# Projection matmuls regrouped into interleaved 64-row halves of two products at a time, with the PE wait padding set to zero

A Trainium2 kernel in raw Bass, reviewed for correctness before it was run.

## The reference

~~~python
import numpy as np
import jax
import jax.numpy as jnp
def _softmax(x, axis=-1):
    return jax.nn.softmax(x, axis=axis)
def _gelu(x):
    return jax.nn.gelu(x, approximate=True)
def _silu(x):
    return jax.nn.silu(x)
def _sigmoid(x):
    return jax.nn.sigmoid(x)
def _layernorm(x, axis=-1, eps=1e-05):
    m = jnp.mean(x, axis=axis, keepdims=True)
    v = jnp.var(x, axis=axis, keepdims=True)
    return (x - m) / jnp.sqrt(v + eps)
def _scatter_add(tgt, idx, src, axis=0):
    return tgt.at[idx].add(src)
def _segment_sum(src, seg, n):
    return jax.ops.segment_sum(src, seg, n)
kernel_name = 'mk_rec_standalone_d1_rec_r8_cd14e1'
def setup_inputs(seed: int=0):
    np.random.seed(seed)
    _w = jnp.asarray
    def _rec_inputs():
        import jax
        import jax.numpy as jnp
        _rk = jax.random.key(seed)
        r_F = -7.10856e-05 + 0.999911 * jax.random.normal(jax.random.fold_in(_rk, 1), (2048, 64, 128), jnp.float32)
        return r_F
    r_F = _rec_inputs()
    def _L0_rec_setup():
        import jax, jax.numpy as jnp
        import numpy as np
        B, NF, D = (1024, 64, 128)
        key = jax.random.key(seed)
        k1, k2, k3, k4 = jax.random.split(key, 4)
        F = jax.random.normal(k1, (B, NF, D), dtype=jnp.float32)
        W = jax.random.normal(k2, (NF, NF, D), dtype=jnp.float32) * 0.05
        K_w = jax.random.normal(k3, (D, D), dtype=jnp.float32) * (1.0 / np.sqrt(D))
        Q_w = jax.random.normal(k4, (D, D), dtype=jnp.float32) * (1.0 / np.sqrt(D))
        return {'F': F, 'W': W, 'K_w': K_w, 'Q_w': Q_w}
    _L0_rec_all = _L0_rec_setup()
    _L0_rec_in = {k: v for k, v in _L0_rec_all.items() if k in ('W', 'K_w', 'Q_w')}
    del _L0_rec_all
    return {'r_F': r_F, 'L0_rec_W': _L0_rec_in['W'], 'L0_rec_K_w': _L0_rec_in['K_w'], 'L0_rec_Q_w': _L0_rec_in['Q_w']}
def reference(r_F, L0_rec_W, L0_rec_K_w, L0_rec_Q_w):
    import jax
    import jax.numpy as jnp
    def _L0_rec_ref(F, W, K_w, Q_w):
        import jax, jax.numpy as jnp
        import numpy as np
        B, NF, D = (1024, 64, 128)
        Kf = jnp.einsum('bjd,ed->bje', F, K_w)
        S = jnp.einsum('bid,bjd->bij', F, Kf)
        out = jnp.einsum('bij,ijd->bid', S, W)
        out = out + jnp.einsum('bid,ed->bie', F, Q_w)
        return out
    y = _L0_rec_ref(r_F, L0_rec_W, L0_rec_K_w, L0_rec_Q_w)
    return y
_drawn_inputs = setup_inputs
def setup_inputs(seed=0):
    import zlib
    import numpy as np
    out = dict(_drawn_inputs(seed))
    spreads = {}
    factors = {}
    for name, (base, spread) in spreads.items():
        noise = np.random.default_rng([zlib.crc32(name.encode()), seed]).standard_normal(out[name].shape)
        drawn = base * np.exp(spread * noise) if base else spread * noise
        out[name] = jnp.asarray(drawn.astype(out[name].dtype))
    for name, factor in factors.items():
        out[name] = (out[name] * factor).astype(out[name].dtype)
    return out
~~~

## The kernel before

This version passed the check below.

~~~python
from contextlib import ExitStack
import concourse.bass as bass
from concourse import mybir
F32 = mybir.dt.float32
F32R = mybir.dt.float32r
ALU = mybir.AluOpType
COPY = mybir.ActivationFunctionType.Copy
P = 128
D = 128
N = 64
B = 2048
TILES = B // P
UNITS = 8
UB = P // UNITS
TOK = UB * N
KP = UB // 2
HALF = N // 2
IR = HALF // UNITS
BANK = 512
CK = BANK // (2 * N)
CHUNKS = UNITS * TOK // BANK
FIRST = 4
PIECES = FIRST * TOK // BANK
PAIRS = UNITS // 2
RING = 6
SPLIT = 3
OBUF = 5
WARM = 7
LATE = 2
FILL = {2: 58}
FILL.update((t, 108) for t in range(3, TILES - 1))
FILL[TILES - 1] = 132
BOTH = [v for v in range(FIRST, TILES * UNITS) if v in (4, 5) or v >= UNITS and v % UNITS in (0, 4, 6)]
def build(nc, f_0, f_t, k_t, q_t, w, out):
    with ExitStack() as ctx:
        def sbuf(name, shape, dt=F32):
            return ctx.enter_context(nc.sbuf_tensor(name, shape, dt))
        def psum(name, shape):
            return ctx.enter_context(nc.psum_tensor(name, shape, F32))
        def sem(name):
            return ctx.enter_context(nc.semaphore(name))
        f_ring = sbuf("f_ring", [D, RING, 2, KP, 2, N])
        f_hi = sbuf("f_hi", [D, SPLIT, TOK], F32R)
        f_lo = sbuf("f_lo", [D, SPLIT, TOK], F32R)
        kf = sbuf("kf", [D, UNITS, KP, 2, N])
        s_t = sbuf("s_t", [P, HALF, P])
        w_sb = sbuf("w_sb", [P, HALF, D])
        q_out = sbuf("q_out", [D, 2, N, P])
        o_sb = sbuf("o_sb", [D, OBUF, 2, IR * P])
        k_raw, q_raw = s_t[:, 0, :], s_t[:, 1, :]
        k_hi = sbuf("k_hi", [D, D], F32R)
        k_lo = sbuf("k_lo", [D, D], F32R)
        q_hi = sbuf("q_hi", [D, D], F32R)
        q_lo = sbuf("q_lo", [D, D], F32R)
        zeros = f_hi[:, 2, 0:P]
        ps = psum("ps", [P, 8, BANK])
        f_half = [sem(f"f_half{n}") for n in range(4)]
        f_first = [sem(f"f_first{n}") for n in range(PIECES)]
        f_in = [sem(f"f_in{n}") for n in range(RING)]
        k_in, q_in, w_in = sem("k_in"), sem("q_in"), sem("w_in")
        o_stored = [sem(f"o_stored{n}") for n in range(OBUF)]
        zeros_done = sem("zeros_done")
        khi_done, klo_done = sem("khi_done"), sem("klo_done")
        qhi_done, qlo_done = sem("qhi_done"), sem("qlo_done")
        fhi_first, fhi_dve, flo_first = sem("fhi_first"), sem("fhi_dve"), sem("flo_first")
        fhi_done, flo_done = sem("fhi_done"), sem("flo_done")
        k_done, kf_copied = sem("k_done"), sem("kf_copied")
        q_done, q_copied = sem("q_done"), sem("q_copied")
        s_done, s_copied, s_copied_act = sem("s_done"), sem("s_copied"), sem("s_copied_act")
        o_done, out_done, out_half = sem("o_done"), sem("out_done"), sem("out_half")
        def q_bank(c):
            late = c - (TILES * CHUNKS - LATE)
            return ps[:, 4 + late if late >= 0 else (2 * c + 1) % 8, :]
        def wait(eng, semaphore, count):
            if count > 0:
                eng.wait_ge(semaphore, count)
        def f_cols(c):
            return f_ring[:, c // 4, c // 2 % 2, c % 2 * CK:(c % 2 + 1) * CK, :, :].rearrange("d k h i -> d (k h i)")
        def f_half_cols(h):
            return f_ring[:, 0, 0, h * (CK // 2):(h + 1) * (CK // 2), :, :].rearrange("d k h i -> d (k h i)")
        def half_cols(h):
            return slice(h * (BANK // 2), (h + 1) * (BANK // 2))
        def piece_cols(c):
            return slice(c % 2 * BANK, (c % 2 + 1) * BANK)
        def f_unit(v):
            return f_ring[:, v // 2 % RING, v % 2, :, :, :].rearrange("d k h i -> d (k h i)")
        def f_loads(v):
            return v // 2 // RING + (1 if v // 2 % RING >= 2 else 0)
        def scores_of(p):
            return ps[:, 2 * p:2 * p + 2, :].rearrange("p e (k s m) -> p s m (e k)", k=KP, s=2)
        def same_cols(p):
            return slice(2 * p * KP, 2 * (p + 1) * KP)
        def cross_cols(p):
            return slice(N + 2 * p * KP, N + 2 * (p + 1) * KP)
        def scores_of_unit(e):
            return ps[:, e, :].rearrange("p (k s m) -> p s m k", k=KP, s=2)
        def same_unit(e):
            return slice(e * KP, (e + 1) * KP)
        def cross_unit(e):
            return slice(N + e * KP, N + (e + 1) * KP)
        lower, upper = slice(0, N), slice(N, P)
        block = ctx.enter_context(nc.Block())
        @block.sync
        def _(sp):
            def load_half(h):
                sp.dma_start(f_half_cols(h), f_0[h // 2, :, half_cols(h % 2)]).then_inc(f_half[h], 16)
            def load_first(c):
                sp.dma_start(f_cols(c), f_0[c, :, :]).then_inc(f_first[c], 16)
            def load_f(p):
                sp.dma_start(f_ring[:, p % RING, :, :, :, :].rearrange("d u k h i -> d (u k h i)"),
                             f_t[p, :, :]).then_inc(f_in[p % RING], 16)
            def store(t, k):
                n = t * UNITS + k
                sp.wait_ge(out_done, n + 1)
                sp.dma_start(out[t, k, :, :],
                             o_sb[:, n % OBUF, :, :].rearrange("d s n -> d (s n)")).then_inc(o_stored[n % OBUF], 16)
            load_half(0)
            load_half(1)
            load_half(3)
            for c in range(2, PIECES):
                load_first(c)
            for p in range(2, RING):
                load_f(p)
            sp.dma_start(w_sb[:, :, :].rearrange("j m d -> j (m d)"), w).then_inc(w_in, 16)
            for t in range(TILES):
                if t >= 1:
                    for k in range(4, UNITS):
                        store(t - 1, k)
                if t < TILES - 1:
                    for k in range(4):
                        store(t, k)
            t = TILES - 1
            slot = t * UNITS % OBUF
            sp.wait_ge(out_half, 1)
            sp.dma_start(out[t, 0, :, 0:IR * P], o_sb[:, slot, 0, :]).then_inc(o_stored[slot], 16)
            sp.wait_ge(out_done, t * UNITS + 1)
            sp.dma_start(out[t, 0, :, IR * P:2 * IR * P], o_sb[:, slot, 1, :]).then_inc(o_stored[slot], 16)
            for k in range(1, UNITS):
                store(t, k)
            for n in range(OBUF):
                uses = len(range(n, TILES * UNITS, OBUF)) + (1 if n == slot else 0)
                sp.wait_ge(o_stored[n], 16 * uses)
        @block.scalar
        def _(act):
            def split_half(h):
                act.wait_ge(f_half[h], 16)
                nc.scalar.activation(f_hi[:, 0, half_cols(h)], f_half_cols(h), COPY).then_inc(fhi_first, 1)
            def split_first(c):
                act.wait_ge(f_first[c], 16)
                wait(act, q_done, 2 * (c // 2 - SPLIT) + 2)
                nc.scalar.activation(f_hi[:, c // 2 % SPLIT, piece_cols(c)], f_cols(c), COPY).then_inc(fhi_first, 1)
            def split_f(v):
                if v >= TILES * UNITS:
                    return
                act.wait_ge(f_in[v // 2 % RING], 16 * f_loads(v))
                act.wait_ge(q_done, 2 * (v - SPLIT) + 2)
                nc.scalar.activation(f_hi[:, v % SPLIT, :], f_unit(v), COPY).then_inc(fhi_done, 1)
            def copy_kf(t, c):
                act.wait_ge(k_done, t * CHUNKS + c + 1)
                nc.scalar.activation(kf[:, c // 2, c % 2 * CK:(c % 2 + 1) * CK, :, :].rearrange("d k h i -> d (k h i)"),
                                     ps[:, 2 * c % 8, :], COPY).then_inc(kf_copied, 1)
            def copy_q(t, c):
                act.wait_ge(q_done, t * CHUNKS + c + 1)
                if c == 0:
                    wait(act, out_done, (t - 1) * UNITS)
                at = c * CK
                nc.scalar.activation(
                    q_out[:, t % 2, :, :].rearrange("d i (h b) -> d i h b", h=2)[:, :, :, at:at + CK],
                    q_bank(t * CHUNKS + c).rearrange("d (k h i) -> d i h k", k=CK, h=2),
                    COPY).then_inc(q_copied, 1)
            def copy_s(t, p):
                act.wait_ge(s_done, t * UNITS + 2 * p + 2)
                src, same, cross = scores_of(p), same_cols(p), cross_cols(p)
                nc.scalar.activation(s_t[:, :, same], src[:, 0, :, :], COPY)
                nc.scalar.activation(s_t[upper, :, cross], src[lower, 1, :, :], COPY)
                nc.scalar.activation(s_t[lower, :, cross], src[upper, 1, :, :], COPY).then_inc(s_copied_act, 1)
            def load_next(t, j):
                p = t * PAIRS + j + RING
                if p < TILES * PAIRS:
                    act.wait_ge(s_done, t * UNITS + 2 * j + 2)
                    act.dma_start(f_ring[:, p % RING, :, :, :, :].rearrange("d u k h i -> d (u k h i)"),
                                  f_t[p, :, :]).then_inc(f_in[p % RING], 16)
            act.dma_start(k_raw, k_t).then_inc(k_in, 16)
            act.dma_start(q_raw, q_t).then_inc(q_in, 16)
            act.dma_start(f_half_cols(2), f_0[1, :, half_cols(0)]).then_inc(f_half[2], 16)
            act.wait_ge(k_in, 16)
            nc.scalar.activation(k_hi[:, :], k_raw, COPY).then_inc(khi_done, 1)
            split_half(0)
            split_half(1)
            act.wait_ge(q_in, 16)
            nc.scalar.activation(q_hi[:, :], q_raw, COPY).then_inc(qhi_done, 1)
            split_half(2)
            split_half(3)
            copy_kf(0, 0)
            copy_q(0, 0)
            split_first(3)
            copy_kf(0, 1)
            copy_q(0, 1)
            copy_kf(0, 2)
            split_first(5)
            copy_q(0, 2)
            copy_kf(0, 3)
            copy_q(0, 3)
            split_first(7)
            for c in range(4, CHUNKS):
                copy_kf(0, c)
                copy_q(0, c)
                if c == 7:
                    split_f(6)
                if c == 9:
                    split_f(7)
                if c == 13:
                    split_f(9)
            split_f(10)
            for t in range(1, TILES):
                copy_s(t - 1, 1)
                copy_s(t - 1, 3)
                load_next(t - 1, 0)
                for c in range(CHUNKS):
                    copy_kf(t, c)
                    if t < TILES - 1 or c < CHUNKS - LATE:
                        copy_q(t, c)
                    if c in (3, 7, 11):
                        load_next(t - 1, c // 4 + 1)
                    if c % 4 == 1:
                        split_f(t * UNITS + 3 + c // 2)
                split_f((t + 1) * UNITS + 2)
            t, e = TILES - 1, UNITS - 1
            copy_s(t, 1)
            copy_s(t, 2)
            act.wait_ge(s_done, t * UNITS + e + 1)
            src, same, cross = scores_of_unit(e), same_unit(e), cross_unit(e)
            nc.scalar.activation(s_t[:, :, same], src[:, 0, :, :], COPY)
            nc.scalar.activation(s_t[upper, :, cross], src[lower, 1, :, :], COPY)
            nc.scalar.activation(s_t[lower, :, cross], src[upper, 1, :, :], COPY).then_inc(s_copied_act, 1)
            for c in range(CHUNKS - LATE, CHUNKS):
                copy_q(t, c)
        @block.vector
        def _(dve):
            def low_half(h):
                dve.wait_ge(fhi_first, h + 1)
                nc.vector.tensor_tensor(f_lo[:, 0, half_cols(h)], f_half_cols(h), f_hi[:, 0, half_cols(h)].bitcast(F32),
                                        ALU.subtract).then_inc(flo_first, 1)
            def low_piece(c):
                slot, cols = c // 2 % SPLIT, piece_cols(c)
                nc.vector.tensor_tensor(f_lo[:, slot, cols], f_cols(c), f_hi[:, slot, cols].bitcast(F32),
                                        ALU.subtract).then_inc(flo_first, 1)
            def low_first(c):
                dve.wait_ge(fhi_first, (c + 7) // 2)
                low_piece(c)
            def both_first(c):
                dve.wait_ge(f_first[c], 16)
                wait(dve, q_done, 2 * (c // 2 - SPLIT) + 2)
                if c == 4:
                    dve.wait_ge(k_done, 1)
                nc.vector.tensor_copy(f_hi[:, c // 2 % SPLIT, piece_cols(c)], f_cols(c)).then_inc(fhi_dve, 1)
                dve.wait_ge(fhi_dve, c // 2)
                low_piece(c)
            def low_unit(v):
                nc.vector.tensor_tensor(f_lo[:, v % SPLIT, :], f_unit(v), f_hi[:, v % SPLIT, :].bitcast(F32),
                                        ALU.subtract).then_inc(flo_done, 1)
            def low_f(v):
                if v >= TILES * UNITS:
                    return
                dve.wait_ge(fhi_done, sum(1 for x in range(FIRST, v + 1) if x not in BOTH))
                low_unit(v)
            def both_f(v):
                if v >= TILES * UNITS:
                    return
                dve.wait_ge(f_in[v // 2 % RING], 16 * f_loads(v))
                dve.wait_ge(q_done, 2 * (v - SPLIT) + 2)
                nc.vector.tensor_copy(f_hi[:, v % SPLIT, :], f_unit(v)).then_inc(fhi_dve, 1)
                dve.wait_ge(fhi_dve, 3 + sum(1 for x in BOTH if x <= v))
                low_unit(v)
            def copy_s(t, p):
                dve.wait_ge(s_done, t * UNITS + 2 * p + 2)
                src, same, cross = scores_of(p), same_cols(p), cross_cols(p)
                nc.vector.tensor_copy(s_t[:, :, same], src[:, 0, :, :])
                nc.vector.tensor_copy(s_t[upper, :, cross], src[lower, 1, :, :])
                nc.vector.tensor_copy(s_t[lower, :, cross], src[upper, 1, :, :]).then_inc(s_copied, 1)
            def sum_out(t, k):
                n = t * UNITS + k
                dve.wait_ge(o_done, n + 1)
                if k == 0:
                    dve.wait_ge(q_copied, (t + 1) * CHUNKS)
                again = 1 if n - OBUF == (TILES - 1) * UNITS else 0
                wait(dve, o_stored[n % OBUF], (n // OBUF + again) * 16)
                bank = 2 * k % 8
                nc.vector.tensor_tensor(
                    o_sb[:, n % OBUF, :, :], ps[:, bank:bank + 2, :],
                    q_out[:, t % 2, :, :].rearrange("d (s m) b -> d s (m b)", s=2)[:, :, k * IR * P:(k + 1) * IR * P],
                    ALU.add).then_inc(out_done, 1)
            def half_sum(k, half):
                t, bank = TILES - 1, 2 * k % 8
                n = t * UNITS + k
                return nc.vector.tensor_tensor(
                    o_sb[:, n % OBUF, half, :], ps[:, bank + half, :],
                    q_out[:, t % 2, half * HALF + k * IR:half * HALF + (k + 1) * IR, :].rearrange("d m b -> d (m b)"),
                    ALU.add)
            nc.vector.memset(zeros.bitcast(F32), 0.0).then_inc(zeros_done, 1)
            dve.wait_ge(khi_done, 1)
            nc.vector.tensor_tensor(k_lo[:, :], k_raw, k_hi[:, :].bitcast(F32),
                                    ALU.subtract).then_inc(klo_done, 1)
            low_half(0)
            low_half(1)
            dve.wait_ge(qhi_done, 1)
            nc.vector.tensor_tensor(q_lo[:, :], q_raw, q_hi[:, :].bitcast(F32),
                                    ALU.subtract).then_inc(qlo_done, 1)
            low_half(2)
            low_half(3)
            for c in range(2, PIECES, 2):
                both_first(c)
                low_first(c + 1)
            both_f(4)
            both_f(5)
            low_f(6)
            low_f(7)
            both_f(8)
            low_f(9)
            for t in range(TILES - 1):
                v = (t + 1) * UNITS
                copy_s(t, 0)
                low_f(v + 2)
                copy_s(t, 2)
                low_f(v + 3)
                both_f(v + 4)
                low_f(v + 5)
                both_f(v + 6)
                low_f(v + 7)
                both_f(v + 8)
                low_f(v + 9)
                for k in range(UNITS):
                    sum_out(t, k)
            t = TILES - 1
            copy_s(t, 0)
            e = UNITS - 2
            dve.wait_ge(s_done, t * UNITS + e + 1)
            src, same, cross = scores_of_unit(e), same_unit(e), cross_unit(e)
            nc.vector.tensor_copy(s_t[:, :, same], src[:, 0, :, :])
            nc.vector.tensor_copy(s_t[upper, :, cross], src[lower, 1, :, :])
            nc.vector.tensor_copy(s_t[lower, :, cross], src[upper, 1, :, :]).then_inc(s_copied, 1)
            n = t * UNITS
            dve.wait_ge(o_done, n + 1)
            dve.wait_ge(q_copied, TILES * CHUNKS)
            dve.wait_ge(o_stored[n % OBUF], n // OBUF * 16)
            half_sum(0, 0).then_inc(out_half, 1)
            half_sum(0, 1).then_inc(out_done, 1)
            for k in range(1, UNITS):
                sum_out(t, k)
        @block.tensor
        def _(pe):
            def three(dst, w_hi, w_lo, hi, lo):
                nc.tensor.matmul(dst, w_hi[:, :], hi, start=True, stop=False)
                nc.tensor.matmul(dst, w_hi[:, :], lo, start=False, stop=False)
                return nc.tensor.matmul(dst, w_lo[:, :], hi, start=False, stop=True)
            def k_product(c):
                three(ps[:, 2 * c % 8, :], k_hi, k_lo, f_hi[:, c // 2 % SPLIT, piece_cols(c)],
                      f_lo[:, c // 2 % SPLIT, piece_cols(c)]).then_inc(k_done, 1)
            def q_product(c):
                three(q_bank(c), q_hi, q_lo, f_hi[:, c // 2 % SPLIT, piece_cols(c)],
                      f_lo[:, c // 2 % SPLIT, piece_cols(c)]).then_inc(q_done, 1)
            def k_halves(c):
                for h in range(2 * c, 2 * c + 2):
                    dst, cols = ps[:, 2 * c, half_cols(h % 2)], half_cols(h)
                    pe.wait_ge(fhi_first, h + 1)
                    nc.tensor.matmul(dst, k_hi[:, :], f_hi[:, 0, cols], start=True, stop=False)
                    pe.wait_ge(klo_done, 1)
                    nc.tensor.matmul(dst, k_lo[:, :], f_hi[:, 0, cols], start=False, stop=False)
                    pe.wait_ge(flo_first, h + 1)
                    ins = nc.tensor.matmul(dst, k_hi[:, :], f_lo[:, 0, cols], start=False, stop=True)
                ins.then_inc(k_done, 1)
            def project(t):
                for c in range(CHUNKS):
                    n = t * CHUNKS + c
                    if n < 2:
                        k_halves(n)
                        if n == 0:
                            pe.wait_ge(qlo_done, 1)
                        q_product(n)
                        continue
                    if n < PIECES:
                        pe.wait_ge(flo_first, n + 3)
                    elif n % 2 == 0:
                        pe.wait_ge(flo_done, n // 2 - FIRST + 1)
                    if c >= 4:
                        pe.wait_ge(kf_copied, n - 3)
                    elif t >= 1:
                        pe.wait_ge(s_copied_act if c % 2 else s_copied, (t - 1) * 2 + c // 2 + 1)
                    k_product(n)
                    if c >= 4:
                        pe.wait_ge(q_copied, n - 3)
                    if t < TILES - 1 or c < CHUNKS - LATE:
                        q_product(n)
                    for x in range(FILL.get(t, 0) * c // CHUNKS, FILL.get(t, 0) * (c + 1) // CHUNKS):
                        pe.wait_ge(zeros_done, 1)
            def scores(t, e):
                v = t * UNITS + e
                for k in range(KP):
                    for h in range(2):
                        rows = f_ring[:, v // 2 % RING, v % 2, k, h, :].rearrange("d (s m) -> d s m", s=2)
                        if h:
                            rows = rows[:, ::-1, :]
                        ins = nc.tensor.matmul(ps[h * N:(h + 1) * N, e, k * N:(k + 1) * N],
                                               kf[:, e, k, h, :], rows, start=True, stop=True)
                ins.then_inc(s_done, 1)
            def scores_tile(t):
                for e in range(UNITS):
                    if t == 0:
                        pe.wait_ge(kf_copied, max(2 * e + 2, 13 + e // 2))
                        if e % 2:
                            pe.wait_ge(q_copied, 13 + e // 2)
                    elif e % 2 == 0:
                        pe.wait_ge(out_done, (t - 1) * UNITS + 5 + e // 2)
                    scores(t, e)
            def row_block(t, k):
                bank = 2 * k % 8
                for x in range(IR):
                    m = k * IR + x
                    for s in range(2):
                        half = slice(s * N, (s + 1) * N)
                        cols = s_t[half, m, :].rearrange("p (h b) -> p h b", h=2)
                        if s:
                            cols = cols[:, ::-1, :]
                        ins = nc.tensor.matmul(ps[:, bank + s, x * P:(x + 1) * P], w_sb[half, m, :], cols,
                                               start=True, stop=True)
                ins.then_inc(o_done, 1)
            def rows_tile(t):
                if t == 0:
                    pe.wait_ge(w_in, 16)
                if t == TILES - 1:
                    pe.wait_ge(s_copied_act, 2 * t + 2)
                    for c in range(CHUNKS - LATE, CHUNKS):
                        q_product(t * CHUNKS + c)
                    pe.wait_ge(s_copied, 2 * t + 2)
                    pe.wait_ge(s_copied_act, 2 * t + 3)
                for k in range(UNITS):
                    if k >= 4:
                        pe.wait_ge(out_done, t * UNITS + k - 3)
                    elif t < TILES - 1:
                        pe.wait_ge(kf_copied, (t + 1) * CHUNKS + 13 + k)
                        pe.wait_ge(q_copied, min((t + 1) * CHUNKS + 13 + k, TILES * CHUNKS - LATE))
                    elif k == 2:
                        pe.wait_ge(q_copied, TILES * CHUNKS)
                    row_block(t, k)
            pe.wait_ge(zeros_done, 1)
            for n in range(WARM):
                nc.tensor.matmul(ps[:, 0, :], zeros, zeros.unsqueeze(1).broadcast_to([D, BANK // P, P]), start=True, stop=True)
            project(0)
            for t in range(TILES):
                scores_tile(t)
                if t < TILES - 1:
                    project(t + 1)
                rows_tile(t)
def kernel(r_F, L0_rec_W, L0_rec_K_w, L0_rec_Q_w):
    import numpy as np
    import concourse.bacc as bacc
    from concourse.bass_utils import run_bass_kernel_spmd
    f = np.asarray(r_F).reshape(B // (2 * UB), 2 * TOK, D)
    arrays = {
        "f_0": np.ascontiguousarray(f[:2].reshape(PIECES, BANK, D).transpose(0, 2, 1)),
        "f_t": np.ascontiguousarray(f.transpose(0, 2, 1)),
        "k_t": np.ascontiguousarray(np.asarray(L0_rec_K_w).T),
        "q_t": np.ascontiguousarray(np.asarray(L0_rec_Q_w).T),
        "w": np.ascontiguousarray(np.asarray(L0_rec_W).reshape(2, HALF, N, D).transpose(0, 2, 1, 3)).reshape(P, HALF * D),
    }
    nc = bacc.Bacc("TRN2", target_bir_lowering=False, num_devices=1, dynamic_dma_scratch_size=1024)
    args = [nc.dram_tensor(n, a.shape, F32, kind="ExternalInput").ap() for n, a in arrays.items()]
    out = nc.dram_tensor("out", (TILES, UNITS, D, 2 * IR * P), F32, kind="ExternalOutput").ap()
    build(nc, *args, out)
    r = run_bass_kernel_spmd(nc, [arrays], core_ids=[0])
    o = np.asarray(r.results[0]["out"]).reshape(TILES, UNITS, D, 2, IR, 2, N)
    return np.ascontiguousarray(o.transpose(0, 6, 5, 3, 1, 4, 2)).reshape(B, N, D)
~~~

## The change

The K and Q projections of a chunk are issued together, each split into a lower and an upper 64-row half of the contraction. While one product runs its three passes on rows 0-63, the other runs on rows 64-127, and then they swap, so two row tiles of the PE array work on two PSUM banks side by side. The last two Q products of the final tile are paired in the same way. The padding waits in `FILL` are set to zero.

~~~diff
--- before.py
+++ after.py
@@ -26,11 +26,11 @@
 SPLIT = 3
 OBUF = 5
 WARM = 7
 LATE = 2
-FILL = {2: 58}
-FILL.update((t, 108) for t in range(3, TILES - 1))
-FILL[TILES - 1] = 132
+FILL = {2: 0}
+FILL.update((t, 0) for t in range(3, TILES - 1))
+FILL[TILES - 1] = 0
 BOTH = [v for v in range(FIRST, TILES * UNITS) if v in (4, 5) or v >= UNITS and v % UNITS in (0, 4, 6)]
 def build(nc, f_0, f_t, k_t, q_t, w, out):
     with ExitStack() as ctx:
         def sbuf(name, shape, dt=F32):
@@ -352,8 +352,25 @@
             def three(dst, w_hi, w_lo, hi, lo):
                 nc.tensor.matmul(dst, w_hi[:, :], hi, start=True, stop=False)
                 nc.tensor.matmul(dst, w_hi[:, :], lo, start=False, stop=False)
                 return nc.tensor.matmul(dst, w_lo[:, :], hi, start=False, stop=True)
+            def passes(dst, w_hi, w_lo, hi, lo, rows, first):
+                yield nc.tensor.matmul(dst, w_hi[rows, :], hi[rows, :], start=first, stop=False)
+                yield nc.tensor.matmul(dst, w_hi[rows, :], lo[rows, :], start=False, stop=False)
+                yield nc.tensor.matmul(dst, w_lo[rows, :], hi[rows, :], start=False, stop=not first)
+            def two_products(a, b):
+                for _ in zip(passes(*a, lower, True), passes(*b, upper, True)):
+                    pass
+                for ins in zip(passes(*b, lower, False), passes(*a, upper, False)):
+                    last_b, last_a = ins
+                return last_a, last_b
+            def piece(c):
+                return f_hi[:, c // 2 % SPLIT, piece_cols(c)], f_lo[:, c // 2 % SPLIT, piece_cols(c)]
+            def kq_product(c):
+                k_last, q_last = two_products((ps[:, 2 * c % 8, :], k_hi, k_lo, *piece(c)),
+                                              (q_bank(c), q_hi, q_lo, *piece(c)))
+                k_last.then_inc(k_done, 1)
+                q_last.then_inc(q_done, 1)
             def k_product(c):
                 three(ps[:, 2 * c % 8, :], k_hi, k_lo, f_hi[:, c // 2 % SPLIT, piece_cols(c)],
                       f_lo[:, c // 2 % SPLIT, piece_cols(c)]).then_inc(k_done, 1)
             def q_product(c):
@@ -383,15 +400,15 @@
                     elif n % 2 == 0:
                         pe.wait_ge(flo_done, n // 2 - FIRST + 1)
                     if c >= 4:
                         pe.wait_ge(kf_copied, n - 3)
+                        pe.wait_ge(q_copied, n - 3)
                     elif t >= 1:
                         pe.wait_ge(s_copied_act if c % 2 else s_copied, (t - 1) * 2 + c // 2 + 1)
-                    k_product(n)
-                    if c >= 4:
-                        pe.wait_ge(q_copied, n - 3)
                     if t < TILES - 1 or c < CHUNKS - LATE:
-                        q_product(n)
+                        kq_product(n)
+                    else:
+                        k_product(n)
                     for x in range(FILL.get(t, 0) * c // CHUNKS, FILL.get(t, 0) * (c + 1) // CHUNKS):
                         pe.wait_ge(zeros_done, 1)
             def scores(t, e):
                 v = t * UNITS + e
@@ -428,10 +445,12 @@
                 if t == 0:
                     pe.wait_ge(w_in, 16)
                 if t == TILES - 1:
                     pe.wait_ge(s_copied_act, 2 * t + 2)
-                    for c in range(CHUNKS - LATE, CHUNKS):
-                        q_product(t * CHUNKS + c)
+                    a, b = TILES * CHUNKS - 2, TILES * CHUNKS - 1
+                    a_last, b_last = two_products((q_bank(a), q_hi, q_lo, *piece(a)), (q_bank(b), q_hi, q_lo, *piece(b)))
+                    a_last.then_inc(q_done, 1)
+                    b_last.then_inc(q_done, 1)
                     pe.wait_ge(s_copied, 2 * t + 2)
                     pe.wait_ge(s_copied_act, 2 * t + 3)
                 for k in range(UNITS):
                     if k >= 4:
~~~

## The check

The check is the build for the chip, then a run in the instruction-level simulator with its race detector on. The run must end, and the outputs must be finite and agree with the reference within bounds. The ways it can end:

A. it passes
B. a data race: two accesses to the same memory (SBUF, PSUM or DRAM) that nothing orders, a PSUM bank conflict among them
C. a semaphore race: a wait that different increments can meet, or an increment or clear that is not ordered with a wait and can change what the wait sees
D. deadlock or hang: instructions wait on each other for ever, whether the build finds the cycle, the simulator stops, or the run times out
E. NaN or inf turns up in an output or on the way
F. wrong values: finite, but they differ from the reference by more than the check allows
G. a read of memory that was never written or still holds another tile's data, or an access out of bounds
H. the build refuses the kernel: no space, an operand or instruction that the hardware rules do not allow, or a check of the builder such as low-precision accumulation
I. the chip stops the program with an error

## The review, before the run

**Issue order.** `two_products(a, b)` emits aL1, bU1, aL2, bU2, aL3, bU3, then bL1, aU1, bL2, aU2, bL3, aU3 (L is `lower`, U is `upper`). `zip` exhausts both generators without dropping a pass. The last matmul of `b` therefore comes before the last matmul of `a`. Every consumer must be checked against that.

**f_hi reuse, DVE side (unsafe).** In `kq_product`, `a` is K and `b` is Q. `q_last` is bL3 and increments `q_done`. After it, aU3 still reads `hi[upper]` of the same piece and increments `k_done`. Before the change, `q_done` came from the last reader of the piece. Refills of `f_hi` still wait only on `q_done`.

- `both_f(5)` waits `q_done >= 2*(5-3)+2 = 6`, which chunk 5 meets at bL3. It then writes `f_hi[:, 2, :]`.
- aU3 of chunk 5 reads `f_hi[64:128, 2, 512:1024]`. That is the same slot.
- The DVE's latest knowledge of `k_done` comes through `low_first(7)`. It waits for `split_first(7)`, which follows `copy_kf(0, 3)`, so it covers only `k_done >= 4`. Chunk 5 needs 6, so nothing orders the read before the write.
- `both_f(4)` needs chunk 3 and is covered by that same chain.
- Later tiles T repeat the fault. `both_f(8T+4)` waits `q_done >= 16T+4`, but `low_f(8T+3)` brings only `k_done >= 16T+2`. `both_f(8T+6)` and `both_f(8T+8)` have the same gap of two.

**f_hi reuse, ACT side (safe).** `split_f(8t+3+c//2)` runs after `copy_kf(t, c)` with c = 1, 5, 9 or 13. That call has already waited on `k_done` for the same chunk.

**f_lo reuse (safe).** Its last reader is aU2, issued before bL3. Matmuls complete in order.

**Late Q pair (unsafe).** Here `a` is chunk 254 in bank 4 and `b` is chunk 255 in bank 5. Both `a_last` and `b_last` increment `q_done`, and `b_last` completes first. `copy_q(15, 14)` waits `q_done >= 255`. Chunk 255's increment meets it while aU3 may still be writing bank 4, which the ACT then reads.

**PSUM row tiles.** bU3 and bL1 are adjacent, use different row tiles and write the same bank. The Trainium skill's "PSUM — Partial Sum Buffer" says different row tiles must not write one bank and quadrant at the same time. `row_block` respects this by sending its halves to `bank + s`. The swap in `two_products` does not. Whether the simulator models this overlap is uncertain.

**PSUM reuse against the copies (safe).** For c >= 4 both `kf_copied` and `q_copied` are waited to `n - 3` before either bank is written. For c < 4 the `s_copied` or `s_copied_act` wait covers banks 2c and 2c+1. Ordinary `copy_kf` and `copy_q` each wait on the last matmul of their own bank.

**Accumulation flags (safe).** `start` is set once per bank, on aL1 or bU1. The matmul covers 128 partitions by 512 columns. Every other pass accumulates, and `stop` falls on the final pass.

**Deadlock (none found).** The earlier `q_copied` wait at `n - 3` needs only chunk n-4, already issued. The first Q copy of a tile waits on outputs two tiles back. Increment totals are unchanged at 256 for `k_done` and for `q_done`. Zero `FILL` removes only waits that are already met.

**Shapes and numerics (safe).** `lower` and `upper` are 0:64 and 64:128 of D = 128, and both operands use the same rows. The sum is the same six partial products regrouped. `row_block` already uses 64-row operands at these offsets in fp32. The same form in `F32R` is new and carries a small build risk.

**Least trusted place:** `q_last.then_inc(q_done, 1)` in `kq_product`, which now releases `f_hi` to `both_f` while the K product still has one read to do.

Chances: A 6%, B 85%, C 2%, D 1%, E 0.5%, F 2%, G 0.5%, H 2.5%, I 0.5%.

Forecast: B

## The result

The version failed with a data race.

~~~text
PsumBankConflict: PSUM bank conflict (core 0): PE WRITE(ps) and the earlier PE WRITE(ps) both use PSUM bank 5, partitions 0-31, and nothing orders them: the earlier instruction is PE instruction #31 and engine PE is only synchronized with PE instructions through #0. PSUM collision: two Tensor Engine matmuls from different row tiles (stationary operands at SBUF partitions 64 and 0, tiling mode 64x128) write the same PSUM bank quadrant (partitions 0-127 and 0-127) without ordering. The PE array runs different row tiles of one tiling mode concurrently; on trn2 this is NRT error 1004 (PSUM_COLLISION) at 4 or more fp32 columns per matmul and silently wrong sums at 1-2 columns. Order the two with a semaphore wait, or put them on different banks. (neuron-cc's scheduler fences such pairs, in a pass concourse does not run; Tile serializes the accesses to each PSUM bank.)
Prior Instruction I-2865 :  PE Matmult out=[dt.float32@ps_set+2560:[[4096, 128], [1, 512]]] in=[dt.float32r@f_hi_set+197632:[[3072, 64], [1, 512]], dt.float32r@q_lo_set+8192:[[128, 64], [1, 128]]] start_tensor_calc=False stop_tensor_calc=False tile_size=(64, 128) tile_position=(64, 0) 
Current Instruction I-2866 :  PE Matmult out=[dt.float32@ps_set+2560:[[4096, 128], [1, 512]]] in=[dt.float32r@f_hi_set+1024:[[3072, 64], [1, 512]], dt.float32r@q_hi_set:[[128, 64], [1, 128]]] start_tensor_calc=False stop_tensor_calc=False tile_size=(64, 128) tile_position=(0, 0) 
~~~

## The repair

A later version passed the same check. Against the failing version:

~~~diff
--- before.py
+++ after.py
@@ -64,6 +64,7 @@
         qhi_done, qlo_done = sem("qhi_done"), sem("qlo_done")
         fhi_first, fhi_dve, flo_first = sem("fhi_first"), sem("fhi_dve"), sem("flo_first")
         fhi_done, flo_done = sem("fhi_done"), sem("flo_done")
+        half_done = sem("half_done")
         k_done, kf_copied = sem("k_done"), sem("kf_copied")
         q_done, q_copied = sem("q_done"), sem("q_copied")
         s_done, s_copied, s_copied_act = sem("s_done"), sem("s_copied"), sem("s_copied_act")
@@ -148,19 +149,23 @@
             def split_first(c):
                 act.wait_ge(f_first[c], 16)
                 wait(act, q_done, 2 * (c // 2 - SPLIT) + 2)
+                wait(act, k_done, 2 * (c // 2 - SPLIT) + 2)
                 nc.scalar.activation(f_hi[:, c // 2 % SPLIT, piece_cols(c)], f_cols(c), COPY).then_inc(fhi_first, 1)
             def split_f(v):
                 if v >= TILES * UNITS:
                     return
                 act.wait_ge(f_in[v // 2 % RING], 16 * f_loads(v))
                 act.wait_ge(q_done, 2 * (v - SPLIT) + 2)
+                act.wait_ge(k_done, 2 * (v - SPLIT) + 2)
                 nc.scalar.activation(f_hi[:, v % SPLIT, :], f_unit(v), COPY).then_inc(fhi_done, 1)
             def copy_kf(t, c):
-                act.wait_ge(k_done, t * CHUNKS + c + 1)
+                n = t * CHUNKS + c
+                act.wait_ge(k_done, n + 1 if n < TILES * CHUNKS - LATE else TILES * CHUNKS)
                 nc.scalar.activation(kf[:, c // 2, c % 2 * CK:(c % 2 + 1) * CK, :, :].rearrange("d k h i -> d (k h i)"),
                                      ps[:, 2 * c % 8, :], COPY).then_inc(kf_copied, 1)
             def copy_q(t, c):
-                act.wait_ge(q_done, t * CHUNKS + c + 1)
+                n = t * CHUNKS + c
+                act.wait_ge(q_done, n + 1 if n < TILES * CHUNKS - LATE else TILES * CHUNKS)
                 if c == 0:
                     wait(act, out_done, (t - 1) * UNITS)
                 at = c * CK
@@ -251,6 +256,7 @@
             def both_first(c):
                 dve.wait_ge(f_first[c], 16)
                 wait(dve, q_done, 2 * (c // 2 - SPLIT) + 2)
+                wait(dve, k_done, 2 * (c // 2 - SPLIT) + 2)
                 if c == 4:
                     dve.wait_ge(k_done, 1)
                 nc.vector.tensor_copy(f_hi[:, c // 2 % SPLIT, piece_cols(c)], f_cols(c)).then_inc(fhi_dve, 1)
@@ -269,6 +275,7 @@
                     return
                 dve.wait_ge(f_in[v // 2 % RING], 16 * f_loads(v))
                 dve.wait_ge(q_done, 2 * (v - SPLIT) + 2)
+                dve.wait_ge(k_done, 2 * (v - SPLIT) + 2)
                 nc.vector.tensor_copy(f_hi[:, v % SPLIT, :], f_unit(v)).then_inc(fhi_dve, 1)
                 dve.wait_ge(fhi_dve, 3 + sum(1 for x in BOTH if x <= v))
                 low_unit(v)
@@ -353,26 +360,36 @@
                 nc.tensor.matmul(dst, w_hi[:, :], hi, start=True, stop=False)
                 nc.tensor.matmul(dst, w_hi[:, :], lo, start=False, stop=False)
                 return nc.tensor.matmul(dst, w_lo[:, :], hi, start=False, stop=True)
-            def passes(dst, w_hi, w_lo, hi, lo, rows, first):
-                yield nc.tensor.matmul(dst, w_hi[rows, :], hi[rows, :], start=first, stop=False)
-                yield nc.tensor.matmul(dst, w_hi[rows, :], lo[rows, :], start=False, stop=False)
-                yield nc.tensor.matmul(dst, w_lo[rows, :], hi[rows, :], start=False, stop=not first)
-            def two_products(a, b):
-                for _ in zip(passes(*a, lower, True), passes(*b, upper, True)):
+            def products(step):
+                n = min(step, TILES * CHUNKS - LATE)
+                if step < TILES * CHUNKS - LATE:
+                    return (q_of(n), q_done), (k_of(n), k_done)
+                if step == n:
+                    return (k_of(n), k_done), (k_of(n + 1), k_done)
+                return (q_of(n), q_done), (q_of(n + 1), q_done)
+            def k_of(c):
+                return ps[:, 2 * c % 8, :], k_hi, k_lo, c
+            def q_of(c):
+                return q_bank(c), q_hi, q_lo, c
+            def passes(dst, w_hi, w_lo, c, rows, first):
+                hi = f_hi[rows, c // 2 % SPLIT, piece_cols(c)]
+                lo = f_lo[rows, c // 2 % SPLIT, piece_cols(c)]
+                yield nc.tensor.matmul(dst, w_hi[rows, :], hi, start=first, stop=False)
+                yield nc.tensor.matmul(dst, w_hi[rows, :], lo, start=False, stop=False)
+                yield nc.tensor.matmul(dst, w_lo[rows, :], hi, start=False, stop=not first)
+            def first_halves(step):
+                (a, _), (b, _) = products(step)
+                for ins_a, ins_b in zip(passes(*a, lower, True), passes(*b, upper, True)):
                     pass
-                for ins in zip(passes(*b, lower, False), passes(*a, upper, False)):
-                    last_b, last_a = ins
-                return last_a, last_b
-            def piece(c):
-                return f_hi[:, c // 2 % SPLIT, piece_cols(c)], f_lo[:, c // 2 % SPLIT, piece_cols(c)]
-            def kq_product(c):
-                k_last, q_last = two_products((ps[:, 2 * c % 8, :], k_hi, k_lo, *piece(c)),
-                                              (q_bank(c), q_hi, q_lo, *piece(c)))
-                k_last.then_inc(k_done, 1)
-                q_last.then_inc(q_done, 1)
-            def k_product(c):
-                three(ps[:, 2 * c % 8, :], k_hi, k_lo, f_hi[:, c // 2 % SPLIT, piece_cols(c)],
-                      f_lo[:, c // 2 % SPLIT, piece_cols(c)]).then_inc(k_done, 1)
+                ins_a.then_inc(half_done, 1)
+                ins_b.then_inc(half_done, 1)
+            def second_halves(step):
+                pe.wait_ge(half_done, 2 * (step - 1))
+                (a, a_sem), (b, b_sem) = products(step)
+                for ins_b, ins_a in zip(passes(*b, lower, False), passes(*a, upper, False)):
+                    pass
+                ins_b.then_inc(b_sem, 1)
+                ins_a.then_inc(a_sem, 1)
             def q_product(c):
                 three(q_bank(c), q_hi, q_lo, f_hi[:, c // 2 % SPLIT, piece_cols(c)],
                       f_lo[:, c // 2 % SPLIT, piece_cols(c)]).then_inc(q_done, 1)
@@ -389,6 +406,8 @@
             def project(t):
                 for c in range(CHUNKS):
                     n = t * CHUNKS + c
+                    if n == TILES * CHUNKS - 1:
+                        break
                     if n < 2:
                         k_halves(n)
                         if n == 0:
@@ -400,16 +419,18 @@
                     elif n % 2 == 0:
                         pe.wait_ge(flo_done, n // 2 - FIRST + 1)
                     if c >= 4:
-                        pe.wait_ge(kf_copied, n - 3)
-                        pe.wait_ge(q_copied, n - 3)
+                        k_pieces = 2 if n == TILES * CHUNKS - LATE else 1
+                        pe.wait_ge(kf_copied, n - 4 + k_pieces)
+                        if k_pieces == 1:
+                            pe.wait_ge(q_copied, n - 3)
                     elif t >= 1:
                         pe.wait_ge(s_copied_act if c % 2 else s_copied, (t - 1) * 2 + c // 2 + 1)
-                    if t < TILES - 1 or c < CHUNKS - LATE:
-                        kq_product(n)
-                    else:
-                        k_product(n)
+                    first_halves(n)
+                    if c >= 1 and n > 2:
+                        second_halves(n - 1)
                     for x in range(FILL.get(t, 0) * c // CHUNKS, FILL.get(t, 0) * (c + 1) // CHUNKS):
                         pe.wait_ge(zeros_done, 1)
+                second_halves(min((t + 1) * CHUNKS - 1, TILES * CHUNKS - LATE))
             def scores(t, e):
                 v = t * UNITS + e
                 for k in range(KP):
@@ -446,10 +467,8 @@
                     pe.wait_ge(w_in, 16)
                 if t == TILES - 1:
                     pe.wait_ge(s_copied_act, 2 * t + 2)
-                    a, b = TILES * CHUNKS - 2, TILES * CHUNKS - 1
-                    a_last, b_last = two_products((q_bank(a), q_hi, q_lo, *piece(a)), (q_bank(b), q_hi, q_lo, *piece(b)))
-                    a_last.then_inc(q_done, 1)
-                    b_last.then_inc(q_done, 1)
+                    first_halves(TILES * CHUNKS - LATE + 1)
+                    second_halves(TILES * CHUNKS - LATE + 1)
                     pe.wait_ge(s_copied, 2 * t + 2)
                     pe.wait_ge(s_copied_act, 2 * t + 3)
                 for k in range(UNITS):
~~~

## Which parts matter

Each of these was run through the same check:

- the repair without its part at lines 272 to 272 (from `nc.vector.tensor_copy(f_hi[:, v % SPLIT, :], f_unit(v)).then_inc(fhi_d`) of the failing version: passed the check
- the repair without its part at lines 151 to 159 (from `nc.scalar.activation(f_hi[:, c // 2 % SPLIT, piece_cols(c)], f_cols(c)`) of the failing version: failed with a data race ("PsumBankConflict: PSUM bank conflict (core 0): Activation READ(ps) and the earlier PE WRITE(ps) both use PSUM bank 4, partitions 0-31, and nothing orders them: the earlier instruction is PE instruction #5877 and engine Activation is only synchronized with PE instructions through #5876. Two engines may not access one 2048-byte PSUM bank within the same 32-partition quadrant at the same time, reads included and whether or not their bytes overlap (here partitions 0-127 on PE and 0-127 on Activation): the bank is one single-ported RAM per partition and the h")
- the repair without its part at lines 163 to 254 (from `act.wait_ge(q_done, t * CHUNKS + c + 1)`) of the failing version: failed with a data race ("PsumBankConflict: PSUM bank conflict (core 0): Activation READ(ps) and the earlier PE WRITE(ps) both use PSUM bank 4, partitions 0-31, and nothing orders them: the earlier instruction is PE instruction #6081 and engine Activation is only synchronized with PE instructions through #6080. Two engines may not access one 2048-byte PSUM bank within the same 32-partition quadrant at the same time, reads included and whether or not their bytes overlap (here partitions 0-127 on PE and 0-127 on Activation): the bank is one single-ported RAM per partition and the h")
- only the part of the repair at lines 67 to 67 (from `k_done, kf_copied = sem("k_done"), sem("kf_copied")`) of the failing version: failed with a data race, as before
- only the part of the repair at lines 151 to 159 (from `nc.scalar.activation(f_hi[:, c // 2 % SPLIT, piece_cols(c)], f_cols(c)`) of the failing version: failed with a data race, as before
- only the part of the repair at lines 163 to 254 (from `act.wait_ge(q_done, t * CHUNKS + c + 1)`) of the failing version: failed with a data race, as before

## Why

**The fault.** `two_products` runs two rounds of six matmuls with nothing between them. In the first, `zip(passes(*a, lower, True), passes(*b, upper, True))`, product b uses stationary rows 64-127. In the second, `zip(passes(*b, lower, False), passes(*a, upper, False))`, b moves to rows 0-63 and keeps its PSUM bank. Its last upper pass and first lower pass are adjacent, come from different row tiles and write one bank. Product a swaps the other way with the same exposure.

**Matching the message.** The first `kq_product` is chunk 2, whose Q bank is (2*2+1)%8 = 5.

- Seven warm-up matmuls and 9 each for chunks 0 and 1 make 25. The six of chunk 2's first round are #26 to #31.
- #31 is b's upper pass 3: `q_lo_set+8192` is row 64, `tile_position=(64, 0)`.
- The next instruction reads `q_hi_set` and `f_hi_set+1024` at `tile_position=(0, 0)`, which is b's lower pass 1.
- Both outputs are `ps_set+2560`, bank 5.

The PE is "only synchronized with PE instructions through #0". The wait before chunk 2, `flo_first >= 5`, is met by DVE and ACT work that depends on no matmul.

**What removes it.** The PE rework splits the rounds into `first_halves` and `second_halves`. The last matmul of each product in the first round increments `half_done`. `pe.wait_ge(half_done, 2 * (step - 1))` opens the second. Steps start at 2, so after `first_halves(step)` the count is exactly 2*(step-1). Matmuls complete in program order, so every first-round write has landed. This is a real ordering. Issuing `first_halves(n)` before `second_halves(n - 1)` puts work on other banks ahead of that wait.

The rework was not run alone. The semaphore declaration alone, the ACT part at 151-159 alone and the part at 163-254 alone each failed as before, so none of them touches the reported conflict.

**The waits to 256.** These close another race. In a pair that shares one semaphore, chunk 255's last matmul is issued before chunk 254's. A wait for 255 can then be met while 254 is still being written.

- Without 151-159 the run failed on bank 4 at #5877. That is 25 + 252*12 + 12 projection matmuls, 15*128 score matmuls and 14*64 row matmuls: the last matmul of the K pair.
- Without 163-254 it failed on bank 4 at #6081: 64 row, 128 score and 12 more matmuls later, the last of the Q pair.

The failing version already held the Q form of this race. The K form exists only because the repair pairs K254 with K255.

**The refill waits.** In the failing version `q_done` came from a matmul issued before the K product's last read of `f_hi`. The repair makes Q product a and K product b, so Q's last pass follows K's and `q_done` again covers both. The added `k_done` waits are then redundant by code order. The run without the one in `both_f` passed. Those in `split_first`, `split_f` and `both_first` were not run apart from the changes they are grouped with.

The zeroed `FILL` stays in the passing version and is unrelated.

**Not settled.** No run shows whether the failing version, given only an ordering between the rounds, would next have stopped at `f_hi`.

## On a chip

It would do harm on a chip. The Trainium skill's "PSUM — Partial Sum Buffer" records that two TensorE writes from different row tiles of one tiling mode into one bank and quadrant raise error 1004 at 4 or more fp32 columns, and these matmuls write 512. The tool message says the same; this kernel was not run on a chip.

## The review in hindsight

The letter was right, and the review wrote down the exact pair in the message: "bU3 and bL1 are adjacent, use different row tiles and write the same bank." It also set this against `row_block`, which sends its halves to `bank + s`.

The flaw is rank. It added "Whether the simulator models this overlap is uncertain" and gave the least trust to `q_last.then_inc(q_done, 1)`. The row-tile conflict occurs inside the first `kq_product`, at chunk 2. The `f_hi` refill it ranked higher needs chunk 5, so code order alone put the bank conflict first.

Its second finding, that `copy_q(15, 14)` can be released by chunk 255's increment, is borne out. With that wait left as it was in the repaired structure, the run raced on bank 4 by exactly one matmul.

Its `f_hi` finding follows from the issue order but was never reached by a run. The repair reverses that order, and the run without the `k_done` wait in `both_f` passed.

## What to carry to other kernels

When a contraction is split over row tiles of the PE array, list the PSUM bank each half writes. Two row tiles of one tiling mode may not write one bank and quadrant unless a semaphore wait or an explicit drain orders them; issue order on the PE does not count.

When products are interleaved, recheck which matmul is issued last. An increment that used to come from the last reader or writer may now come earlier, and if two products share one semaphore, a wait for the first can be met by the second.
